# Conditional residual convolution block with attention-mixed weights for 32 batch items

A Trainium2 kernel in raw Bass, and a series of changes to it. Each change is traced through the code, then its result is given.

A small network of matmuls and `Gelu` activations feeds a softmax, whose weights mix K = 8 kernels per layer into `a0_all` and `a23_all`. The Tensor engine multiplies the two halves of `a23_all` into `m_all`, and the sync queue sends `a0_all` and `m_all` through DRAM to replicate them by phase. For each of 32 batch items the Tensor engine then runs a pointwise layer into `aux_ps`, a grouped nine-tap convolution into `cv_ps`, and the merged output layer into `aux_ps`, or into `cv_ps` for the last item. Operands are split into high and low float32r parts by the Scalar, Vector and GpSimd engines, and each product of split operands is the sum of three matmuls. Every order between engines and DMA queues comes from explicit semaphore waits, and most buffers of the batch loop alternate between two copies.

## The inputs

The reference program's inputs, by name, type and shape:

~~~text
x: float32 [32, 128, 2048]
cond_128: float32 [32, 128]
fside_S_0: float32 [128]
L0_cond_W0: float32 [128, 128]
L0_cond_b0: float32 [128]
L0_cond_W1: float32 [128, 128]
L0_cond_b1: float32 [128]
L0_cond_W2: float32 [128, 8]
L0_cond_b2: float32 [8]
L0_cond_weight: float32 [8, 128, 128, 1]
L0_cond_bias_k: float32 [8, 128]
L1_cond_weight: float32 [128, 32, 9]
L1_cond_c_weight: float32 [128, 128]
L2_cond_W0: float32 [128, 128]
L2_cond_b0: float32 [128]
L2_cond_W1: float32 [128, 128]
L2_cond_b1: float32 [128]
L2_cond_W2: float32 [128, 8]
L2_cond_b2: float32 [8]
L2_cond_weight: float32 [8, 128, 128, 1]
L2_cond_bias_k: float32 [8, 128]
L3_cond_W0: float32 [128, 128]
L3_cond_b0: float32 [128]
L3_cond_W1: float32 [128, 128]
L3_cond_b1: float32 [128]
L3_cond_W2: float32 [128, 8]
L3_cond_b2: float32 [8]
L3_cond_weight: float32 [8, 128, 128, 1]
L3_cond_bias_k: float32 [8, 128]
~~~

## The kernel

This version passes the check below.

~~~python
import itertools
from contextlib import ExitStack
import concourse.bass as bass
from concourse import mybir
F32 = mybir.dt.float32
F32R = mybir.dt.float32r
ALU = mybir.AluOpType
ACT = mybir.ActivationFunctionType
AX_X = mybir.AxisListType.X
P = 128
B = 32
L = 2048
K = 8
PH = 4
G = 4
CG = P // G
T = L // PH
TAPS = 9
SHIFTS = 3
TAPMATS = SHIFTS * PH
NL = 3
OG = 16
NOG = P // OG
HO = OG // 2
HALF_ROWS = P // 2
ROUND = 2
ROUNDS = NOG // ROUND
MIXES = NL * ROUNDS
DMA = 16
PAIR = 2
QUAD = 4
HALVES = 2
PER = PH // HALVES
YBUFS = 4
CONV_A = 18
LAG = 3
LAST_WAIT = 5
N_COND, N_W0, N_B0, N_B1 = 0, B, B + NL * P, B + NL * P + NL
N_W1 = N_B1 + NL
N_W2 = N_W1 + NL * P
N_B2 = N_W2 + NL * K
N_ONES = N_B2 + K
NB = NL * B
NET_COLS = N_ONES + NB
def half_rows(h):
    return slice(HALF_ROWS * h, HALF_ROWS * (h + 1))
def rows(g):
    return slice(CG * g, CG * (g + 1))
def wait(eng, semaphore, value):
    if value > 0:
        eng.wait_ge(semaphore, value)
def cond_resid_kernel(nc, x, net, consts, mix, bias, conv, c_weight, w3, out):
    with ExitStack() as ctx:
        def sb(name, shape, dt=F32):
            return ctx.enter_context(nc.sbuf_tensor(name, shape, dt))
        def sem(name):
            return ctx.enter_context(nc.semaphore(name))
        def two(name, shape, dt=F32):
            return [sb(f"{name}{j}", shape, dt) for j in range(2)]
        x_sb = two("x_sb", [P, G, T])
        x_hi = two("x_hi", [P, PER, T], F32R)
        x_lo = two("x_lo", [P, PER, T], F32R)
        x1_hi = two("x1_hi", [P, PH, T + 2], F32R)
        x1_lo = two("x1_lo", [P, PH, T + 2], F32R)
        x2_hi = two("x2_hi", [P, G, T], F32R)
        x2_lo = two("x2_lo", [P, G, T], F32R)
        y_all = sb("y_all", [P, YBUFS, PER, T])
        a0_hi = two("a0_hi", [P, G, P], F32R)
        a0_lo = two("a0_lo", [P, G, P], F32R)
        m_hi = two("m_hi", [P, G, P], F32R)
        m_lo = two("m_lo", [P, G, P], F32R)
        a0_rep = sb("a0_rep", [P, 2, G, PAIR, P])
        m_rep = sb("m_rep", [P, 2, G, PAIR, P])
        a0_all = sb("a0_all", [P, B, P])
        m_all = sb("m_all", [P, B, P])
        conv_hi = sb("conv_hi", [P, TAPMATS, P], F32R)
        conv_lo = sb("conv_lo", [P, TAPMATS, P], F32R)
        c0_all = sb("c0_all", [P, B])
        d_all = sb("d_all", [P, B, G])
        e_all = sb("e_all", [P, B])
        consts_sb = sb("consts_sb", [P, P + OG + HO + G + CG])
        eye_sb, diagonal_sb = consts_sb[:, 0:P], consts_sb[:, P:P + OG]
        mask_sb = consts_sb[:, P + OG:P + OG + HO]
        fside_sb, eye32_sb = consts_sb[:, P + OG + HO:P + OG + HO + G], consts_sb[:, P + OG + HO + G:]
        a0_dram = nc.dram_tensor("a0_pairs", [B // PAIR, P, PAIR * P], F32).ap()
        m_dram = nc.dram_tensor("m_pairs", [B // PAIR, P, PAIR * P], F32).ap()
        conv_f = sb("conv_f", [P, TAPMATS, P])
        cw_sb = sb("cw_sb", [P, G, P])
        bias_sb = sb("bias_sb", [K, NL, P])
        att3_sb = sb("att3_sb", [P, B])
        hid0 = sb("hid0", [P, NL, B])
        hid1 = sb("hid1", [P, NL, B])
        lmax = sb("lmax", [NB, 1])
        lsub = sb("lsub", [NB, K])
        lexp = sb("lexp", [NB, K])
        lsum = sb("lsum", [NB, 1])
        linv = sb("linv", [NB, 1])
        exps = sb("exps", [NB, 2, K, HO])
        inverses = sb("inverses", [NB, NB])
        att_hi = sb("att_hi", [P, NL, B], F32R)
        att_t = sb("att_t", [K, NL, B])
        c2_att = sb("c2_att", [P, NOG, B])
        def by_og(flat, at):
            return flat[:, at:at + NOG * P].rearrange("p (g m) -> p g m", g=NOG)
        m_flat = m_all[:].rearrange("p n m -> p (n m)")
        mix_f = [by_og(m_flat, NOG * P * n) for n in range(NL)]
        mix_diagonal = [m_flat[:, NOG * P * n:NOG * P * n + NOG * (P + OG)].rearrange(
            "p (g m) -> p g m", g=NOG)[:, :, 0:OG] for n in range(NL)]
        bias2_rows = by_og(a0_rep[:].rearrange("p s g k m -> p (s g k m)"), NOG * P)[0:K]
        rep_flat = m_rep[:].rearrange("p s g k m -> p (s g k m)")
        net_sb = rep_flat[:, 0:NET_COLS]
        w3_sb = by_og(rep_flat, NOG * P)
        x2_flat = [[b[:].rearrange("p g t -> p (g t)") for b in pair] for pair in (x2_hi, x2_lo)]
        mix_parts = [[by_og(x2_flat[half][n // 2], NOG * P * (n % 2)) for half in range(2)] for n in range(NL)]
        def by_batch(flat, at):
            return flat[:, at:at + B * HO].rearrange("p (b o) -> p b o", b=B)
        spread = [[by_batch(b[:].rearrange("p j m -> p (j m)"), 0) for b in (conv_hi, conv_lo)]]
        spread += [[by_batch(x2_flat[half][1], NOG * P + B * HO * n) for half in range(2)] for n in range(NL - 1)]
        a23_all = [y_all[:].rearrange("p s q t -> p (s q t)").rearrange("p (n m) -> p n m", n=B), m_all]
        cond_sb = net_sb[:, N_COND:N_COND + B]
        w0_sb = net_sb[:, N_W0:N_W0 + NL * P].rearrange("p (n m) -> p n m", n=NL)
        w1_sb = net_sb[:, N_W1:N_W1 + NL * P].rearrange("p (n m) -> p n m", n=NL)
        w2_sb = net_sb[:, N_W2:N_W2 + NL * K].rearrange("p (n k) -> p n k", n=NL)
        b2_sb, ones_sb = net_sb[0:NL, N_B2:N_B2 + K], net_sb[0:NL, N_ONES:N_ONES + NB]
        b0_sb, b1_sb = net_sb[:, N_B0:N_B0 + NL], net_sb[:, N_B1:N_B1 + NL]
        def banks(name, n):
            return ctx.enter_context(nc.psum_tensor(name, [P, n, T], F32))
        cv_ps = banks("cv_ps", G)
        aux_ps = banks("aux_ps", G)
        net_loaded = sem("net_loaded")
        net2_loaded = sem("net2_loaded")
        consts_loaded = sem("consts_loaded")
        mix_loaded = [sem(f"mix_loaded{n}") for n in range(NL)]
        bias_loaded = sem("bias_loaded")
        conv_loaded = sem("conv_loaded")
        e_loaded = sem("e_loaded")
        x_loaded = [sem(f"x_loaded{j}") for j in range(2)]
        x_first = [sem(f"x_first{j}") for j in range(2)]
        a0_rep_loaded = [sem(f"a0_rep_loaded{j}") for j in range(2)]
        m_rep_loaded = [sem(f"m_rep_loaded{j}") for j in range(2)]
        stored = [sem(f"stored{j}") for j in range(YBUFS)]
        a0_saved = [sem(f"a0_saved{j}") for j in range(2)]
        m_saved = [sem(f"m_saved{j}") for j in range(2)]
        chain = sem("chain")
        pool_chain = sem("pool_chain")
        h_made = [sem(f"h{n}_made") for n in range(2)]
        gelus = [sem(f"gelus{n}") for n in range(2)]
        logits_made = sem("logits_made")
        logits_less_max = sem("logits_less_max")
        exp_done = sem("exp_done")
        exps_ready = sem("exps_ready")
        linv_made = sem("linv_made")
        inverses_made = sem("inverses_made")
        att_made = sem("att_made")
        att_split = sem("att_split")
        att3_ready = sem("att3_ready")
        att_t_made = sem("att_t_made")
        att_t_ready = sem("att_t_ready")
        spread_hi = [sem(f"spread_hi{n}") for n in range(NL)]
        spread_lo = [sem(f"spread_lo{n}") for n in range(NL)]
        mix_split = [sem(f"mix_split{n}") for n in range(NL)]
        mix_made = sem("mix_made")
        mix_eyed = [sem(f"mix_eyed{n}") for n in range(NL)]
        mix_out_v = sem("mix_out_v")
        mix_out_a = sem("mix_out_a")
        c_made = sem("c_made")
        bias_out = sem("bias_out")
        c2_att_ready = sem("c2_att_ready")
        e_made = sem("e_made")
        e_out = sem("e_out")
        m_made = sem("m_made")
        m_out = sem("m_out")
        zero_cols = sem("zero_cols")
        conv_split = sem("conv_split")
        a0_split = sem("a0_split")
        m_split = sem("m_split")
        x_hi_done = sem("x_hi_done")
        x_lo_done = sem("x_lo_done")
        l0_done = sem("l0_done")
        x1_hi_done = sem("x1_hi_done")
        x1_lo_done = sem("x1_lo_done")
        conv_done = sem("conv_done")
        x2_hi_done = sem("x2_hi_done")
        x2_lo_done = sem("x2_lo_done")
        y_done = sem("y_done")
        y_out = sem("y_out")
        last_out = sem("last_out")
        prep_ps = [cv_ps[:, 2, :], cv_ps[:, 3, :], cv_ps[:, 0, :], cv_ps[:, 1, :]]
        RING = len(prep_ps)
        def mix_bank(n, half):
            return prep_ps[(2 * n + half) % RING]
        def mix_columns(n, half):
            layer, j = n // ROUNDS, ROUND * OG * (n % ROUNDS)
            to = a0_all if layer == 0 else a23_all[layer - 1]
            return to[:, :, j:j + ROUND * OG].rearrange("p b (g h o) -> p h g b o", g=ROUND, h=2)[:, half]
        h_ps = [[cv_ps[:, h, 0:B]] + [aux_ps[:, 2 + h, B * n:B * (n + 1)] for n in range(NL - 1)] for h in range(2)]
        logits_ps = cv_ps[:, 2, 0:K]
        d_ps = aux_ps[:, 3, 96:96 + G * B].rearrange("p (g n) -> p g n", g=G)
        c2_ps = aux_ps[:, 3, 256:256 + NOG * B].rearrange("p (g n) -> p g n", g=NOG)
        c0_ps = aux_ps[:, 2, 256:256 + B]
        att_ps = aux_ps[:, 0, 0:NB].rearrange("p (n b) -> p n b", b=B)
        att_lo_ps = aux_ps[:, 0, 128:128 + NB].rearrange("p (n b) -> p n b", b=B)
        att_t_ps = aux_ps[0:K, 1, 0:NB].rearrange("k (n b) -> k n b", b=B)
        QUAD_RING = RING - 1
        e_ps = prep_ps[QUAD_RING][:, 0:B]
        block = ctx.enter_context(nc.Block())
        @block.sync
        def _(sp):
            def load_half(n, h):
                sp.dma_start(x_sb[n % 2][:, PER * h:PER * (h + 1)],
                             x[n, :, PER * h:PER * (h + 1), :]).then_inc(x_first[h], DMA)
            def load(n):
                wait(sp, x_lo_done, HALVES * (n - 1))
                sp.dma_start(x_sb[n % 2][:], x[n]).then_inc(x_loaded[n % 2], DMA)
            def save(src, scratch, first, last, saved):
                sp.dma_start(scratch[first:last].rearrange("q p x -> p q x"),
                             src[:, PAIR * first:PAIR * last, :].rearrange("p (q n) m -> p q (n m)",
                                                                           n=PAIR)).then_inc(saved, DMA)
            def replicate(scratch, dst, loaded, pair, phases):
                for p in phases:
                    sp.dma_start(dst[rows(p), pair % 2].rearrange("c g n m -> c g (n m)"),
                                 scratch[pair].rearrange("(g c) x -> c g x", g=G)).then_inc(loaded[pair % 2], DMA)
            def replicate_a0(pair, phases):
                if pair < B // PAIR:
                    sp.wait_ge(a0_saved[min(pair, 1)], DMA)
                    wait(sp, a0_split, 2 * PAIR * (pair - 1))
                    replicate(a0_dram, a0_rep, a0_rep_loaded, pair, phases)
            def replicate_m(pair, phases):
                if pair < B // PAIR:
                    sp.wait_ge(m_saved[min(PAIR * pair // QUAD, 1)], DMA)
                    wait(sp, m_split, 2 * PAIR * (pair - 1))
                    replicate(m_dram, m_rep, m_rep_loaded, pair, phases)
            def store_last(p):
                k = HALVES * (B - 1) + p // PER
                if p % 2 == 0:
                    sp.wait_ge(y_out, PH * (B - 1) + p // 2 + 1)
                else:
                    sp.wait_ge(last_out, p // 2 + 1)
                sp.dma_start(out[B - 1, :, p, :], y_all[:, k % YBUFS, p % PER]).then_inc(stored[k % YBUFS], DMA)
            def store(n, h):
                k = HALVES * n + h
                sp.wait_ge(y_out, PH * n + PER * (h + 1))
                sp.dma_start(out[n, :, PER * h:PER * (h + 1), :], y_all[:, k % YBUFS]).then_inc(stored[k % YBUFS], DMA)
            sp.dma_start(net_sb[:, :N_W1], net[:, :N_W1]).then_inc(net_loaded, DMA)
            sp.dma_start(net_sb[:, N_W1:], net[:, N_W1:]).then_inc(net2_loaded, DMA)
            sp.dma_start(consts_sb[:], consts).then_inc(consts_loaded, DMA)
            for n in range(1, NL):
                sp.dma_start(mix_f[n], mix[:, n]).then_inc(mix_loaded[n], DMA)
            sp.dma_start(cw_sb[:], c_weight).then_inc(bias_loaded, DMA)
            sp.dma_start(bias_sb[:], bias[:, :NL * P].rearrange("k (n m) -> k n m", n=NL)).then_inc(bias_loaded, DMA)
            load_half(0, 0)
            load_half(0, 1)
            sp.dma_start(conv_f[:], conv).then_inc(conv_loaded, DMA)
            sp.dma_start(bias2_rows, bias[:, NL * P:].rearrange("k (g m) -> k g m", g=NOG)).then_inc(e_loaded, DMA)
            sp.dma_start(w3_sb, w3).then_inc(e_loaded, DMA)
            load(1)
            sp.wait_ge(mix_out_v, ROUNDS)
            sp.wait_ge(mix_out_a, ROUNDS)
            save(a0_all, a0_dram, 0, 1, a0_saved[0])
            replicate_a0(0, range(PH))
            save(a0_all, a0_dram, 1, B // PAIR, a0_saved[1])
            load(2)
            sp.wait_ge(c_made, 1)
            replicate_a0(1, range(PH))
            sp.wait_ge(m_out, 1)
            save(m_all, m_dram, 0, QUAD // PAIR, m_saved[0])
            sp.wait_ge(e_made, 1)
            sp.wait_ge(bias_out, 2)
            replicate_m(0, range(PH))
            load(3)
            sp.wait_ge(m_out, B // QUAD)
            save(m_all, m_dram, QUAD // PAIR, B // PAIR, m_saved[1])
            for n in range(B):
                part = range(PER * (n % 2), PER * (n % 2 + 1))
                replicate_a0(n // 2 + 2, part)
                replicate_m(n // 2 + 1, part)
                if n + 4 < B:
                    load(n + 4)
                if 0 <= n - 1 < B - 1:
                    store(n - 1, 0)
                    store(n - 1, 1)
            for p in range(PH):
                store_last(p)
            for j in range(YBUFS):
                parts = HALVES * B // YBUFS + (j in [(HALVES * (B - 1) + h) % YBUFS for h in range(HALVES)])
                sp.wait_ge(stored[j], DMA * parts)
        @block.tensor
        def _(pe):
            def hidden(layer, n):
                pe.wait_ge(net2_loaded if layer else net_loaded, DMA)
                if layer:
                    pe.wait_ge(gelus[0], n + 1)
                w, a = (w1_sb[:, n, :], hid0[:, n, :]) if layer else (w0_sb[:, n, :], cond_sb)
                pe.matmul(h_ps[layer][n], w, a, start=True, stop=True).then_inc(h_made[layer], 1)
            def logits():
                pe.matmul(logits_ps[0:NB], ones_sb, b2_sb, start=True, stop=False, skip_group_check=True)
                for n in range(NL):
                    pe.wait_ge(gelus[1], n + 1)
                    mm = pe.matmul(logits_ps[rows(n)], hid1[:, n, :], w2_sb[:, n, :], start=False, stop=True,
                                   skip_group_check=True)
                mm.then_inc(logits_made, 1)
            def attention():
                pe.wait_ge(exps_ready, 1)
                pe.wait_ge(inverses_made, 1)
                pe.matmul(att_ps.rearrange("p n b -> p (n b)"), exps[:].rearrange("q h k o -> q (h k o)"),
                          inverses[:], start=True, stop=True).then_inc(att_made, 1)
                pe.matmul(att_t_ps.rearrange("k n b -> k (n b)"), lexp[:], inverses[:], start=True,
                          stop=True).then_inc(att_t_made, 1)
            def warm(n):
                for _ in range(n):
                    pe.matmul(prep_ps[RING - 1][:, 0:P], w0_sb[:, 0, :], w0_sb[:, 1, :], start=True, stop=True)
            def bias_d():
                pe.wait_ge(bias_loaded, 2 * DMA)
                for g in range(G):
                    pe.matmul(d_ps[:, g, :], cw_sb[:, g, :], cond_sb, start=True, stop=True)
            def mixture(n):
                layer, j = n // ROUNDS, n % ROUNDS
                wait(pe, mix_out_v, n - 1)
                wait(pe, mix_out_a, n - 1)
                (w_hi, w_lo), (a_hi, a_lo) = mix_parts[layer], spread[layer]
                for k, (w, a) in enumerate(((w_hi, a_hi), (w_lo, a_hi), (w_hi, a_lo))):
                    if j == 0:
                        pe.wait_ge(mix_split[layer], min(k, 1) + 1)
                        pe.wait_ge((spread_hi, spread_lo)[k // 2][layer], 1)
                    for i in range(ROUND):
                        for h in range(2):
                            mm = pe.matmul(mix_bank(n, h)[:, B * HO * i:B * HO * (i + 1)],
                                           w[half_rows(h), ROUND * j + i, :],
                                           a[half_rows(h)].rearrange("p b o -> p (b o)"), start=(k == 0 and i == 0),
                                           stop=(k == 2), skip_group_check=True)
                mm.then_inc(mix_made, 1)
            def quad_product(m):
                if m == 0:
                    pe.wait_ge(mix_out_v, MIXES)
                    pe.wait_ge(mix_out_a, MIXES)
                wait(pe, m_out, m + 1 - QUAD_RING)
                for k in range(QUAD):
                    n = QUAD * m + k
                    mm = pe.matmul(prep_ps[m % QUAD_RING][:, P * k:P * (k + 1)], a23_all[0][:, n, :],
                                   a23_all[1][:, n, :], start=True, stop=True)
                mm.then_inc(m_made, 1)
            def bias_0():
                pe.wait_ge(att_t_ready, 1)
                pe.matmul(c0_ps, bias_sb[:, 0, :], att_t[:, 0, :], start=True, stop=True)
            def bias_2(groups):
                pe.wait_ge(e_loaded, 2 * DMA)
                for g in groups:
                    mm = pe.matmul(c2_ps[:, g, :], bias2_rows[:, g, :], att_t[:, 1, :], start=True, stop=True)
                return mm
            def bias_e(groups):
                if 0 in groups:
                    pe.wait_ge(c2_att_ready, 1)
                    for n in range(1, NL):
                        pe.matmul(e_ps, bias_sb[:, n, :], att_t[:, n, :], start=(n == 1), stop=False)
                for g in groups:
                    mm = pe.matmul(e_ps, w3_sb[:, g, :], c2_att[:, g, :], start=False, stop=(g == NOG - 1))
                return mm
            def layer0_steps(n, p):
                if n == 0 and p == 0:
                    pe.wait_ge(spread_lo[NL - 1], 1)
                    pe.wait_ge(att_t_ready, 1)
                    pe.wait_ge(c2_att_ready, 1)
                    pe.wait_ge(bias_out, 2)
                pe.wait_ge(a0_split, 2 * (n + 1))
                wait(pe, y_out, PH * (n - 3) + p + 1)
                i, steps = 0, 3 * G
                for g in range(G):
                    h = g // PER
                    if g % PER == 0:
                        pe.wait_ge(x_lo_done, HALVES * n + h + 1)
                    for w, a in ((a0_hi, x_hi), (a0_lo, x_hi), (a0_hi, x_lo)):
                        mm = pe.matmul(aux_ps[:, p, :], w[n % 2][rows(p), g, :], a[h][rows(p), g % PER, :],
                                       start=(i == 0), stop=(i == steps - 1))
                        i += 1
                        if i == steps:
                            mm.then_inc(l0_done, 1)
                        yield
            def conv_steps(n, g):
                if n == 0 and g == 0:
                    pe.wait_ge(conv_split, 2)
                    pe.wait_ge(zero_cols, 4)
                    pe.wait_ge(m_out, B // QUAD)
                    pe.wait_ge(e_out, 1)
                pe.wait_ge(x1_lo_done, PH * (n + 1))
                wait(pe, x2_lo_done, PH * (n - 1) + g + 1)
                i, steps = 0, 3 * TAPMATS
                for j in range(TAPMATS):
                    s, q = j // PH, j % PH
                    for w, a in ((conv_hi, x1_hi), (conv_lo, x1_hi), (conv_hi, x1_lo)):
                        mm = pe.matmul(cv_ps[:, g, :], w[rows(g), j, :], a[n % 2][rows(g), q, s:s + T],
                                       start=(i == 0), stop=(i == steps - 1))
                        i += 1
                        if i == steps:
                            mm.then_inc(conv_done, 1)
                        yield
            def out_bank(n, p):
                return (cv_ps if n == B - 1 else aux_ps)[:, p, :]
            def out_steps(n, p):
                pe.wait_ge(m_split, 2 * (n + 1))
                pe.wait_ge(x2_lo_done, PH * (n + 1))
                if n + 2 < B:
                    pe.wait_ge(x1_lo_done, PH * (n + 2) + p + 1)
                elif n + 2 == B:
                    pe.wait_ge(y_out, PH * (n - 1) + p + 1)
                i, steps = 0, 3 * G
                for g in range(G):
                    for w, a in ((m_hi, x2_hi), (m_lo, x2_hi), (m_hi, x2_lo)):
                        mm = pe.matmul(out_bank(n, p), w[n % 2][rows(p), g, :], a[n % 2][rows(p), g, :],
                                       start=(i == 0), stop=(i == steps - 1))
                        i += 1
                        if i == steps:
                            mm.then_inc(y_done, 1)
                        yield
            def lane(g):
                for _ in range(LAG * g):
                    yield
                for n in range(B - 1):
                    yield from layer0_steps(n + 1, g)
                    conv = conv_steps(n, g)
                    if 0 < n < B - 2:
                        yield from itertools.islice(conv, CONV_A)
                        yield from out_steps(n - 1, g)
                    yield from conv
                yield from out_steps(B - 3, g)
                yield from conv_steps(B - 1, g)
                yield from out_steps(B - 2, g)
                for _ in range(LAST_WAIT - LAG * g):
                    yield
                yield from out_steps(B - 1, g)
            def in_turn(quads):
                while sum([next(q, True) is None for q in quads]):
                    pass
            for n in range(NL):
                hidden(0, n)
            for n in range(NL):
                hidden(1, n)
            logits()
            warm(4)
            attention()
            warm(1)
            for n in range(MIXES):
                mixture(n)
            bias_d()
            quad_product(0)
            bias_0()
            bias_2(range(0, 4))
            quad_product(1)
            bias_2(range(4, NOG)).then_inc(c_made, 1)
            quad_product(2)
            quad_product(3)
            in_turn([layer0_steps(0, p) for p in range(PH)])
            quad_product(4)
            bias_e(range(0, 4))
            quad_product(5)
            bias_e(range(4, NOG)).then_inc(e_made, 1)
            quad_product(6)
            quad_product(7)
            in_turn([lane(g) for g in range(G)])
        @block.scalar
        def _(act):
            def gelu(layer, n):
                bias, to = ((b0_sb, hid0), (b1_sb, hid1))[layer]
                act.wait_ge(h_made[layer], NL if n else 1)
                nc.scalar.activation(to[:, n, :], h_ps[layer][n], ACT.Gelu, bias=bias[:, n:n + 1]).then_inc(gelus[layer], 1)
            def mix_evacuate(n):
                act.wait_ge(mix_made, n + 1)
                nc.scalar.activation(mix_columns(n, 1),
                                     mix_bank(n, 1).rearrange("p (g b o) -> p g b o", g=ROUND, b=B),
                                     ACT.Identity).then_inc(mix_out_a, 1)
            act.dma_start(mix_f[0], mix[:, 0]).then_inc(mix_loaded[0], DMA)
            for layer in range(2):
                for n in range(NL):
                    gelu(layer, n)
            act.wait_ge(logits_less_max, 1)
            nc.scalar.activation(lexp[:], lsub[:], ACT.Exp).then_inc(exp_done, 1)
            act.wait_ge(exp_done, 1)
            nc.scalar.activation(exps[:], lexp[:].unsqueeze(1).unsqueeze(3).to_broadcast([NB, 2, K, HO]),
                                 ACT.Identity).then_inc(exps_ready, 1)
            act.wait_ge(consts_loaded, DMA)
            act.wait_ge(linv_made, 1)
            nc.scalar.activation(inverses[:], eye_sb[0:NB, 0:NB], ACT.Identity,
                                 scale=linv[:]).then_inc(inverses_made, 1)
            def split_x_hi(h):
                act.wait_ge(x_first[h], DMA)
                nc.scalar.activation(x_hi[h][:], x_sb[0][:, PER * h:PER * (h + 1)], ACT.Identity).then_inc(x_hi_done, 1)
            def split_mix_hi(n):
                act.wait_ge(mix_eyed[n], 1)
                nc.scalar.activation(mix_parts[n][0], mix_f[n], ACT.Identity).then_inc(mix_split[n], 1)
            def x1_out(n):
                for p in range(PH):
                    act.wait_ge(l0_done, PH * n + p + 1)
                    nc.scalar.activation(x1_hi[n % 2][:, p, 1:T + 1], aux_ps[:, p, :], ACT.Identity,
                                         bias=c0_all[:, n:n + 1]).then_inc(x1_hi_done, 1)
            def x2_out(n):
                for g in range(G):
                    act.wait_ge(conv_done, PH * n + g + 1)
                    nc.scalar.activation(x2_hi[n % 2][:, g, :], cv_ps[:, g, :], ACT.Identity,
                                         bias=d_all[:, n, g:g + 1]).then_inc(x2_hi_done, 1)
            def evacuate_y(n, phases=range(PH)):
                for p in phases:
                    k = HALVES * n + p // PER
                    if p % PER == 0:
                        wait(act, stored[k % YBUFS], DMA * (k // YBUFS))
                    act.wait_ge(y_done, PH * n + p + 1)
                    bank = cv_ps if n == B - 1 else aux_ps
                    nc.scalar.activation(y_all[:, k % YBUFS, p % PER, :], bank[:, p, :], ACT.Identity,
                                         bias=e_all[:, n:n + 1]).then_inc(y_out, 1)
            def m_evacuate(m):
                act.wait_ge(m_made, m + 1)
                nc.scalar.activation(m_all[:, QUAD * m:QUAD * (m + 1), :].rearrange("p n m -> p (n m)"),
                                     prep_ps[m % QUAD_RING], ACT.Identity).then_inc(m_out, 1)
            split_mix_hi(1)
            split_mix_hi(2)
            for n in range(MIXES):
                mix_evacuate(n)
            split_x_hi(0)
            split_x_hi(1)
            for m in range(4):
                m_evacuate(m)
            act.wait_ge(bias_out, 2)
            x1_out(0)
            for m in range(4, B // QUAD):
                m_evacuate(m)
            act.wait_ge(e_out, 1)
            for n in range(B):
                if 0 < n:
                    x2_out(n - 1)
                if n + 1 < B:
                    x1_out(n + 1)
                if 0 < n < B - 2:
                    evacuate_y(n - 1)
            evacuate_y(B - 3)
            x2_out(B - 1)
            evacuate_y(B - 2)
            evacuate_y(B - 1, range(0, PH, 2))
        @block.gpsimd
        def _(pool):
            for j in range(2):
                for buf in (x1_hi[j], x1_lo[j]):
                    nc.gpsimd.memset(buf[:, :, 0:T + 2:T + 1].bitcast(F32), 0.0).then_inc(zero_cols, 1)
            def add_identity(n):
                pool.wait_ge(mix_loaded[n], DMA)
                nc.gpsimd.tensor_tensor(mix_diagonal[n], mix_diagonal[n],
                                        diagonal_sb.unsqueeze(1).to_broadcast([P, NOG, OG]),
                                        ALU.add).then_inc(mix_eyed[n], 1)
            def split_mix_lo(n):
                pool.wait_ge(mix_eyed[n], 1)
                pool.wait_ge(mix_split[n], 1)
                nc.gpsimd.tensor_tensor(mix_parts[n][1], mix_f[n], mix_parts[n][0].bitcast(F32),
                                        ALU.subtract).then_inc(mix_split[n], 1)
            def split_a0(n):
                pair = n // PAIR
                src = a0_rep[:, pair % 2, :, n % PAIR, :]
                pool.wait_ge(a0_rep_loaded[pair % 2], DMA * PH * (pair // 2 + 1))
                wait(pool, l0_done, PH * (n - 1))
                nc.gpsimd.tensor_copy(a0_hi[n % 2][:], src).then_inc(a0_split, 1)
                pool.wait_ge(a0_split, 2 * n + 1)
                nc.gpsimd.tensor_tensor(a0_lo[n % 2][:], src, a0_hi[n % 2][:].bitcast(F32),
                                        ALU.subtract).then_inc(a0_split, 1)
            def split_m(n):
                pair = n // PAIR
                src = m_rep[:, pair % 2, :, n % PAIR, :]
                pool.wait_ge(m_rep_loaded[pair % 2], DMA * PH * (pair // 2 + 1))
                wait(pool, y_done, PH * (n - 1))
                nc.gpsimd.tensor_copy(m_hi[n % 2][:], src).then_inc(m_split, 1)
                pool.wait_ge(m_split, 2 * n + 1)
                nc.gpsimd.tensor_tensor(m_lo[n % 2][:], src, m_hi[n % 2][:].bitcast(F32),
                                        ALU.subtract).then_inc(m_split, 1)
            pool.wait_ge(consts_loaded, DMA)
            add_identity(0)
            add_identity(1)
            split_mix_lo(0)
            add_identity(2)
            split_mix_lo(1)
            split_mix_lo(2)
            pool.wait_ge(conv_loaded, DMA)
            for q in range(PH):
                centre = conv_f[:, PH + q, rows(q)]
                nc.gpsimd.tensor_tensor(centre, centre, eye32_sb, ALU.add).then_inc(pool_chain, 1)
            pool.wait_ge(pool_chain, PH)
            pool.wait_ge(mix_made, ROUNDS)
            nc.gpsimd.tensor_copy(conv_hi[:], conv_f[:]).then_inc(conv_split, 1)
            pool.wait_ge(conv_split, 1)
            nc.gpsimd.tensor_tensor(conv_lo[:], conv_f[:], conv_hi[:].bitcast(F32), ALU.subtract).then_inc(conv_split, 1)
            split_a0(0)
            split_a0(1)
            for n in range(B):
                if n + 2 < B:
                    split_a0(n + 2)
                split_m(n)
        @block.vector
        def _(dve):
            steps = [0]
            def after(ins):
                steps[0] += 1
                ins.then_inc(chain, 1)
                dve.wait_ge(chain, steps[0])
            def mix_evacuate(n):
                dve.wait_ge(mix_made, n + 1)
                nc.vector.tensor_copy(mix_columns(n, 0),
                                      mix_bank(n, 0).rearrange("p (g b o) -> p g b o", g=ROUND,
                                                               b=B)).then_inc(mix_out_v, 1)
            def split_x_lo(n, h):
                dve.wait_ge(x_hi_done, HALVES * n + h + 1)
                nc.vector.tensor_tensor(x_lo[h][:], x_sb[n % 2][:, PER * h:PER * (h + 1)], x_hi[h][:].bitcast(F32),
                                        ALU.subtract).then_inc(x_lo_done, 1)
            def split_x(n, h):
                dve.wait_ge(x_loaded[n % 2], DMA * ((n + 1) // 2 if n % 2 else n // 2))
                wait(dve, l0_done, PH * n)
                nc.vector.tensor_copy(x_hi[h][:], x_sb[n % 2][:, PER * h:PER * (h + 1)]).then_inc(x_hi_done, 1)
                split_x_lo(n, h)
            def x1_out(n):
                for p in range(PH):
                    dve.wait_ge(x1_hi_done, PH * n + p + 1)
                    nc.vector.scalar_tensor_tensor(x1_lo[n % 2][:, p, 1:T + 1], aux_ps[:, p, :], c0_all[:, n:n + 1],
                                                   x1_hi[n % 2][:, p, 1:T + 1].bitcast(F32), ALU.add,
                                                   ALU.subtract).then_inc(x1_lo_done, 1)
            def x2_out(n):
                for g in range(G):
                    dve.wait_ge(x2_hi_done, PH * n + g + 1)
                    nc.vector.scalar_tensor_tensor(x2_lo[n % 2][:, g, :], cv_ps[:, g, :], d_all[:, n, g:g + 1],
                                                   x2_hi[n % 2][:, g, :].bitcast(F32), ALU.add,
                                                   ALU.subtract).then_inc(x2_lo_done, 1)
            def spread_part(layer, half):
                src = (att_ps, att_lo_ps)[half][:, layer, :]
                nc.vector.tensor_tensor(spread[layer][half], src.unsqueeze(2).to_broadcast([P, B, HO]),
                                        mask_sb.unsqueeze(1).to_broadcast([P, B, HO]),
                                        ALU.mult).then_inc((spread_hi, spread_lo)[half][layer], 1)
            dve.wait_ge(mix_eyed[0], 1)
            nc.vector.tensor_copy(mix_parts[0][0], mix_f[0]).then_inc(mix_split[0], 1)
            dve.wait_ge(logits_made, 1)
            after(nc.vector.tensor_reduce(lmax[:], logits_ps[0:NB], AX_X, ALU.max))
            nc.vector.tensor_tensor(lsub[:], logits_ps[0:NB], lmax[:].to_broadcast([NB, K]),
                                    ALU.subtract).then_inc(logits_less_max, 1)
            dve.wait_ge(exp_done, 1)
            after(nc.vector.tensor_reduce(lsum[:], lexp[:], AX_X, ALU.add))
            nc.vector.reciprocal(linv[:], lsum[:]).then_inc(linv_made, 1)
            dve.wait_ge(consts_loaded, DMA)
            dve.wait_ge(att_made, 1)
            spread_part(0, 0)
            nc.vector.tensor_copy(att_hi[:], att_ps).then_inc(att_split, 1)
            dve.wait_ge(att_split, 1)
            nc.vector.tensor_tensor(att_lo_ps, att_ps, att_hi[:].bitcast(F32), ALU.subtract).then_inc(att_split, 1)
            dve.wait_ge(att_split, 2)
            spread_part(0, 1)
            spread_part(1, 0)
            spread_part(1, 1)
            nc.vector.tensor_copy(att3_sb[:], att_ps[:, 2, :]).then_inc(att3_ready, 1)
            dve.wait_ge(att_t_made, 1)
            nc.vector.tensor_copy(att_t[:], att_t_ps).then_inc(att_t_ready, 1)
            mix_evacuate(0)
            spread_part(2, 0)
            mix_evacuate(1)
            spread_part(2, 1)
            for n in range(2, MIXES):
                mix_evacuate(n)
            split_x_lo(0, 0)
            split_x_lo(0, 1)
            dve.wait_ge(c_made, 1)
            nc.vector.tensor_copy(c0_all[:], c0_ps).then_inc(bias_out, 1)
            nc.vector.tensor_tensor(d_all[:].rearrange("p n g -> p g n"), d_ps,
                                    fside_sb.unsqueeze(2).to_broadcast([P, G, B]), ALU.add).then_inc(bias_out, 1)
            dve.wait_ge(att3_ready, 1)
            nc.vector.tensor_tensor(c2_att[:], c2_ps, att3_sb[:].unsqueeze(1).to_broadcast([P, NOG, B]),
                                    ALU.mult).then_inc(c2_att_ready, 1)
            dve.wait_ge(e_made, 1)
            nc.vector.tensor_copy(e_all[:], e_ps).then_inc(e_out, 1)
            dve.wait_ge(bias_out, 2)
            x1_out(0)
            split_x(1, 0)
            split_x(1, 1)
            for n in range(B + 1):
                if 0 < n:
                    x2_out(n - 1)
                if n + 1 < B:
                    x1_out(n + 1)
                if n + 2 < B:
                    split_x(n + 2, 0)
                    split_x(n + 2, 1)
            for p in range(1, PH, 2):
                k = HALVES * (B - 1) + p // PER
                dve.wait_ge(stored[k % YBUFS], DMA * (k // YBUFS))
                dve.wait_ge(y_done, PH * (B - 1) + p + 1)
                nc.vector.tensor_scalar(y_all[:, k % YBUFS, p % PER, :], cv_ps[:, p, :], e_all[:, B - 1:B], None,
                                        ALU.add).then_inc(last_out, 1)
_INS = ["x", "net", "consts", "mix", "bias", "conv", "c_weight", "w3"]
def kernel(**inputs):
    import numpy as np
    import concourse.bacc as bacc
    from concourse.bass_utils import run_bass_kernel_spmd
    a = {n: np.asarray(v) for n, v in inputs.items()}
    layers = ("L0", "L2", "L3")
    def stack(name, axis):
        return np.stack([a[f"{n}_cond_{name}"] for n in layers], axis=axis)
    taps = a["L1_cond_weight"].reshape(G, CG, CG, TAPS)
    conv = np.zeros((G, CG, SHIFTS, PH, PH, CG), np.float32)
    for s in range(SHIFTS):
        for q in range(PH):
            for p in range(PH):
                k = PH * (s - 1) + q - p + TAPS // 2
                if 0 <= k < TAPS:
                    conv[:, :, s, q, p, :] = taps[:, :, :, k].transpose(0, 2, 1)
    def by_phase(m):
        m = m.reshape(m.shape[0], G, 1, CG)
        return np.broadcast_to(m, (m.shape[0], G, PH, CG)).reshape(m.shape[0], G, P)
    def by_columns(m):
        return m.reshape(K, NOG, 2, HO, P).transpose(2, 0, 3, 1, 4).reshape(P, NOG, P)
    w = [a[f"{n}_cond_weight"][..., 0] for n in layers]
    laid = {
        "x": a["x"].reshape(B, G, CG, T, PH).transpose(0, 4, 2, 1, 3).reshape(B, P, G, T),
        "net": np.concatenate([a["cond_128"].T, stack("W0", 1).reshape(P, NL * P), stack("b0", 1), stack("b1", 1),
                               stack("W1", 1).reshape(P, NL * P), stack("W2", 1).reshape(P, NL * K),
                               np.concatenate([np.concatenate([stack("b2", 0), np.eye(NL, dtype=np.float32).repeat(B, 1)],
                                                              axis=1),
                                               np.zeros((P - NL, K + NB), np.float32)])], axis=1),
        "consts": np.concatenate([np.eye(P, dtype=np.float32), np.eye(OG, dtype=np.float32).reshape(2, 1, HO, OG).repeat(K, 1).reshape(P, OG),
                                  np.tile(np.eye(HO, dtype=np.float32), (2 * K, 1)),
                                  by_phase(a["fside_S_0"].reshape(1, P))[0].T,
                                  np.tile(np.eye(CG, dtype=np.float32), (G, 1))], axis=1),
        "mix": np.stack([by_columns(w[0]), by_columns(w[1].transpose(0, 2, 1)), by_columns(w[2])], axis=1),
        "bias": np.concatenate([stack("bias_k", 1).reshape(K, NL * P), np.broadcast_to(
            a["L2_cond_bias_k"].reshape(K, NOG, 2, 1, HO), (K, NOG, 2, K, HO)).reshape(K, NOG * P)], axis=1),
        "w3": by_columns(w[2].transpose(0, 2, 1)),
        "conv": conv.reshape(P, TAPMATS, P),
        "c_weight": by_phase(a["L1_cond_c_weight"].T),
    }
    nc = bacc.Bacc("TRN2", target_bir_lowering=False, num_devices=1)
    arrays, args = {}, []
    for name in _INS:
        v = np.ascontiguousarray(laid[name])
        arrays[f"in_{name}_dram"] = v
        args.append(nc.dram_tensor(f"in_{name}_dram", v.shape, mybir.dt.from_np(v.dtype), kind="ExternalInput").ap())
    args.append(nc.dram_tensor("out_dram", (B, P, PH, T), F32, kind="ExternalOutput").ap())
    cond_resid_kernel(nc, *args)
    got = run_bass_kernel_spmd(nc, [arrays], core_ids=[0]).results[0]["out_dram"]
    return np.ascontiguousarray(got.transpose(0, 1, 3, 2)).reshape(B, P, L)
~~~

## The check

Each version is built for the chip and then run in the instruction-level simulator with its race detector on. The run must end, and the outputs must be finite and agree with the reference within bounds. A version can fail by a data race (a PSUM bank conflict among them), a semaphore race, a deadlock, NaN or inf, wrong values, a read of memory that it has not written, or a refusal by the build. The simulator fills memory that was never written with NaN and refuses most reads of bytes that still belong to an earlier tile.

## Change 1, to the kernel above

~~~diff
--- before.py
+++ after.py
@@ -187,17 +187,18 @@
         last_out = sem("last_out")
         prep_ps = [cv_ps[:, 2, :], cv_ps[:, 3, :], cv_ps[:, 0, :], cv_ps[:, 1, :]]
         RING = len(prep_ps)
+        MIX_RING = 3
         def mix_bank(n, half):
-            return prep_ps[(2 * n + half) % RING]
+            return (*prep_ps, aux_ps[:, 2, :], aux_ps[:, 3, :])[2 * (n % MIX_RING) + half]
         def mix_columns(n, half):
             layer, j = n // ROUNDS, ROUND * OG * (n % ROUNDS)
             to = a0_all if layer == 0 else a23_all[layer - 1]
             return to[:, :, j:j + ROUND * OG].rearrange("p b (g h o) -> p h g b o", g=ROUND, h=2)[:, half]
-        h_ps = [[cv_ps[:, h, 0:B]] + [aux_ps[:, 2 + h, B * n:B * (n + 1)] for n in range(NL - 1)] for h in range(2)]
+        h_ps = [[cv_ps[:, h, 0:B]] + [aux_ps[:, 2 * h + n, 0:B] for n in range(NL - 1)] for h in range(2)]
         logits_ps = cv_ps[:, 2, 0:K]
-        d_ps = aux_ps[:, 3, 96:96 + G * B].rearrange("p (g n) -> p g n", g=G)
+        d_ps = aux_ps[:, 1, 128:128 + G * B].rearrange("p (g n) -> p g n", g=G)
         c2_ps = aux_ps[:, 3, 256:256 + NOG * B].rearrange("p (g n) -> p g n", g=NOG)
-        c0_ps = aux_ps[:, 2, 256:256 + B]
+        c0_ps = aux_ps[:, 1, 256:256 + B]
         att_ps = aux_ps[:, 0, 0:NB].rearrange("p (n b) -> p n b", b=B)
         att_lo_ps = aux_ps[:, 0, 128:128 + NB].rearrange("p (n b) -> p n b", b=B)
         att_t_ps = aux_ps[0:K, 1, 0:NB].rearrange("k (n b) -> k n b", b=B)
@@ -243,6 +244,7 @@
                 sp.dma_start(out[n, :, PER * h:PER * (h + 1), :], y_all[:, k % YBUFS]).then_inc(stored[k % YBUFS], DMA)
             sp.dma_start(net_sb[:, :N_W1], net[:, :N_W1]).then_inc(net_loaded, DMA)
             sp.dma_start(net_sb[:, N_W1:], net[:, N_W1:]).then_inc(net2_loaded, DMA)
+            sp.dma_start(mix_f[0], mix[:, 0]).then_inc(mix_loaded[0], DMA)
             sp.dma_start(consts_sb[:], consts).then_inc(consts_loaded, DMA)
             for n in range(1, NL):
                 sp.dma_start(mix_f[n], mix[:, n]).then_inc(mix_loaded[n], DMA)
@@ -311,12 +313,13 @@
                     pe.matmul(prep_ps[RING - 1][:, 0:P], w0_sb[:, 0, :], w0_sb[:, 1, :], start=True, stop=True)
             def bias_d():
                 pe.wait_ge(bias_loaded, 2 * DMA)
+                pe.wait_ge(att_t_ready, 1)
                 for g in range(G):
                     pe.matmul(d_ps[:, g, :], cw_sb[:, g, :], cond_sb, start=True, stop=True)
             def mixture(n):
                 layer, j = n // ROUNDS, n % ROUNDS
-                wait(pe, mix_out_v, n - 1)
-                wait(pe, mix_out_a, n - 1)
+                wait(pe, mix_out_v, n + 1 - MIX_RING)
+                wait(pe, mix_out_a, n + 1 - MIX_RING)
                 (w_hi, w_lo), (a_hi, a_lo) = mix_parts[layer], spread[layer]
                 for k, (w, a) in enumerate(((w_hi, a_hi), (w_lo, a_hi), (w_hi, a_lo))):
                     if j == 0:
@@ -340,7 +343,6 @@
                                    a23_all[1][:, n, :], start=True, stop=True)
                 mm.then_inc(m_made, 1)
             def bias_0():
-                pe.wait_ge(att_t_ready, 1)
                 pe.matmul(c0_ps, bias_sb[:, 0, :], att_t[:, 0, :], start=True, stop=True)
             def bias_2(groups):
                 pe.wait_ge(e_loaded, 2 * DMA)
@@ -437,12 +439,11 @@
             logits()
             warm(4)
             attention()
-            warm(1)
             for n in range(MIXES):
                 mixture(n)
             bias_d()
+            bias_0()
             quad_product(0)
-            bias_0()
             bias_2(range(0, 4))
             quad_product(1)
             bias_2(range(4, NOG)).then_inc(c_made, 1)
@@ -460,7 +461,7 @@
         def _(act):
             def gelu(layer, n):
                 bias, to = ((b0_sb, hid0), (b1_sb, hid1))[layer]
-                act.wait_ge(h_made[layer], NL if n else 1)
+                act.wait_ge(h_made[layer], n + 1)
                 nc.scalar.activation(to[:, n, :], h_ps[layer][n], ACT.Gelu, bias=bias[:, n:n + 1]).then_inc(gelus[layer], 1)
             def mix_evacuate(n):
                 act.wait_ge(mix_made, n + 1)
@@ -521,12 +522,13 @@
             x1_out(0)
             for m in range(4, B // QUAD):
                 m_evacuate(m)
-            act.wait_ge(e_out, 1)
             for n in range(B):
                 if 0 < n:
                     x2_out(n - 1)
                 if n + 1 < B:
                     x1_out(n + 1)
+                if n == 1:
+                    act.wait_ge(e_out, 1)
                 if 0 < n < B - 2:
                     evacuate_y(n - 1)
             evacuate_y(B - 3)
@@ -663,12 +665,12 @@
             dve.wait_ge(att3_ready, 1)
             nc.vector.tensor_tensor(c2_att[:], c2_ps, att3_sb[:].unsqueeze(1).to_broadcast([P, NOG, B]),
                                     ALU.mult).then_inc(c2_att_ready, 1)
-            dve.wait_ge(e_made, 1)
-            nc.vector.tensor_copy(e_all[:], e_ps).then_inc(e_out, 1)
             dve.wait_ge(bias_out, 2)
             x1_out(0)
             split_x(1, 0)
             split_x(1, 1)
+            dve.wait_ge(e_made, 1)
+            nc.vector.tensor_copy(e_all[:], e_ps).then_inc(e_out, 1)
             for n in range(B + 1):
                 if 0 < n:
                     x2_out(n - 1)
~~~

The change gives the mixtures a ring of three bank pairs, moves `h_ps`, `d_ps` and `c0_ps`, adds a sync-queue load of `mix_f[0]`, and shifts several waits. Two things are to be checked: whether `att_t_ps` has been copied out of bank 1 of `aux_ps` before `bias_d` writes there, and whether every DMA into `mix_f[0]` has landed when `add_identity(0)` passes its wait on `mix_loaded[0]`.

`att_t_ps` is `aux_ps[0:K, 1, 0:NB]`, and `d_ps` now takes columns 128 to 255 of the same bank. The Vector engine's `nc.vector.tensor_copy(att_t[:], att_t_ps)` adds 1 to `att_t_ready` when it completes, and `bias_d` runs `pe.wait_ge(att_t_ready, 1)` ahead of its four matmuls. The read ends before the write, so this place holds.

`mix_f[0]` is columns 0 to 1023 of `m_all`. The sync queue issues `sp.dma_start(mix_f[0], mix[:, 0])`, and the Scalar engine still opens with `act.dma_start(mix_f[0], mix[:, 0])`. Neither waits for the other. Each adds 16 to `mix_loaded[0]`, 32 in all, while `add_identity(0)` waits for 16.

The Trainium skill's page "DMA: Bandwidth & Descriptors" says that only a waited completion semaphore orders two DMAs, and that two in flight on one semaphore can fill a count before the earlier one has fully landed. The two writes of `m_all` are therefore unordered, and a late one can wipe out the identity already added to the diagonal. This is a data race.

Verdict: it fails with a data race.

Result: the version failed with a data race.

~~~text
RaceCondition: Single-core race (core 0)
WRITE(m_all) without proper synchronization with prior op WRITE(m_all) that updates mix_loaded0 to 16, but this WRITE only waited on mix_loaded0 >= 0. Both are SDMA packets (numbered per (queue, engine) ring, over the whole run, in the order their producers registered them): prior is packets on HWDGE queue of Activation (qActDynamicHW) engines 0,1,2,3,4,5,6,7,8,9,10,11,12,13,14,15 (#0 on engine 0); current is packets on HWDGE queue of SP (qSPDynamicHW) engines 0,1,2,3,4,5,6,7,8,9,10,11,12,13,14,15 (#2 on engine 0): different DMA queues, and nothing but a waited semaphore orders packets across  [cut]
[cut]
~~~

## Change 2, to the kernel above

This one passes the check and is taken as given; a later change starts from it.

~~~diff
--- before.py
+++ after.py
@@ -187,17 +187,18 @@
         last_out = sem("last_out")
         prep_ps = [cv_ps[:, 2, :], cv_ps[:, 3, :], cv_ps[:, 0, :], cv_ps[:, 1, :]]
         RING = len(prep_ps)
+        MIX_RING = 3
         def mix_bank(n, half):
-            return prep_ps[(2 * n + half) % RING]
+            return (*prep_ps, aux_ps[:, 2, :], aux_ps[:, 3, :])[2 * (n % MIX_RING) + half]
         def mix_columns(n, half):
             layer, j = n // ROUNDS, ROUND * OG * (n % ROUNDS)
             to = a0_all if layer == 0 else a23_all[layer - 1]
             return to[:, :, j:j + ROUND * OG].rearrange("p b (g h o) -> p h g b o", g=ROUND, h=2)[:, half]
-        h_ps = [[cv_ps[:, h, 0:B]] + [aux_ps[:, 2 + h, B * n:B * (n + 1)] for n in range(NL - 1)] for h in range(2)]
+        h_ps = [[cv_ps[:, h, 0:B]] + [aux_ps[:, 2 * h + n, 0:B] for n in range(NL - 1)] for h in range(2)]
         logits_ps = cv_ps[:, 2, 0:K]
-        d_ps = aux_ps[:, 3, 96:96 + G * B].rearrange("p (g n) -> p g n", g=G)
+        d_ps = aux_ps[:, 1, 128:128 + G * B].rearrange("p (g n) -> p g n", g=G)
         c2_ps = aux_ps[:, 3, 256:256 + NOG * B].rearrange("p (g n) -> p g n", g=NOG)
-        c0_ps = aux_ps[:, 2, 256:256 + B]
+        c0_ps = aux_ps[:, 1, 256:256 + B]
         att_ps = aux_ps[:, 0, 0:NB].rearrange("p (n b) -> p n b", b=B)
         att_lo_ps = aux_ps[:, 0, 128:128 + NB].rearrange("p (n b) -> p n b", b=B)
         att_t_ps = aux_ps[0:K, 1, 0:NB].rearrange("k (n b) -> k n b", b=B)
@@ -243,6 +244,7 @@
                 sp.dma_start(out[n, :, PER * h:PER * (h + 1), :], y_all[:, k % YBUFS]).then_inc(stored[k % YBUFS], DMA)
             sp.dma_start(net_sb[:, :N_W1], net[:, :N_W1]).then_inc(net_loaded, DMA)
             sp.dma_start(net_sb[:, N_W1:], net[:, N_W1:]).then_inc(net2_loaded, DMA)
+            sp.dma_start(mix_f[0], mix[:, 0]).then_inc(mix_loaded[0], DMA)
             sp.dma_start(consts_sb[:], consts).then_inc(consts_loaded, DMA)
             for n in range(1, NL):
                 sp.dma_start(mix_f[n], mix[:, n]).then_inc(mix_loaded[n], DMA)
@@ -315,8 +317,8 @@
                     pe.matmul(d_ps[:, g, :], cw_sb[:, g, :], cond_sb, start=True, stop=True)
             def mixture(n):
                 layer, j = n // ROUNDS, n % ROUNDS
-                wait(pe, mix_out_v, n - 1)
-                wait(pe, mix_out_a, n - 1)
+                wait(pe, mix_out_v, n + 1 - MIX_RING)
+                wait(pe, mix_out_a, n + 1 - MIX_RING)
                 (w_hi, w_lo), (a_hi, a_lo) = mix_parts[layer], spread[layer]
                 for k, (w, a) in enumerate(((w_hi, a_hi), (w_lo, a_hi), (w_hi, a_lo))):
                     if j == 0:
@@ -340,7 +342,6 @@
                                    a23_all[1][:, n, :], start=True, stop=True)
                 mm.then_inc(m_made, 1)
             def bias_0():
-                pe.wait_ge(att_t_ready, 1)
                 pe.matmul(c0_ps, bias_sb[:, 0, :], att_t[:, 0, :], start=True, stop=True)
             def bias_2(groups):
                 pe.wait_ge(e_loaded, 2 * DMA)
@@ -437,12 +438,11 @@
             logits()
             warm(4)
             attention()
-            warm(1)
             for n in range(MIXES):
                 mixture(n)
             bias_d()
+            bias_0()
             quad_product(0)
-            bias_0()
             bias_2(range(0, 4))
             quad_product(1)
             bias_2(range(4, NOG)).then_inc(c_made, 1)
@@ -460,14 +460,13 @@
         def _(act):
             def gelu(layer, n):
                 bias, to = ((b0_sb, hid0), (b1_sb, hid1))[layer]
-                act.wait_ge(h_made[layer], NL if n else 1)
+                act.wait_ge(h_made[layer], n + 1)
                 nc.scalar.activation(to[:, n, :], h_ps[layer][n], ACT.Gelu, bias=bias[:, n:n + 1]).then_inc(gelus[layer], 1)
             def mix_evacuate(n):
                 act.wait_ge(mix_made, n + 1)
                 nc.scalar.activation(mix_columns(n, 1),
                                      mix_bank(n, 1).rearrange("p (g b o) -> p g b o", g=ROUND, b=B),
                                      ACT.Identity).then_inc(mix_out_a, 1)
-            act.dma_start(mix_f[0], mix[:, 0]).then_inc(mix_loaded[0], DMA)
             for layer in range(2):
                 for n in range(NL):
                     gelu(layer, n)
@@ -521,12 +520,13 @@
             x1_out(0)
             for m in range(4, B // QUAD):
                 m_evacuate(m)
-            act.wait_ge(e_out, 1)
             for n in range(B):
                 if 0 < n:
                     x2_out(n - 1)
                 if n + 1 < B:
                     x1_out(n + 1)
+                if n == 1:
+                    act.wait_ge(e_out, 1)
                 if 0 < n < B - 2:
                     evacuate_y(n - 1)
             evacuate_y(B - 3)
@@ -663,12 +663,12 @@
             dve.wait_ge(att3_ready, 1)
             nc.vector.tensor_tensor(c2_att[:], c2_ps, att3_sb[:].unsqueeze(1).to_broadcast([P, NOG, B]),
                                     ALU.mult).then_inc(c2_att_ready, 1)
-            dve.wait_ge(e_made, 1)
-            nc.vector.tensor_copy(e_all[:], e_ps).then_inc(e_out, 1)
             dve.wait_ge(bias_out, 2)
             x1_out(0)
             split_x(1, 0)
             split_x(1, 1)
+            dve.wait_ge(e_made, 1)
+            nc.vector.tensor_copy(e_all[:], e_ps).then_inc(e_out, 1)
             for n in range(B + 1):
                 if 0 < n:
                     x2_out(n - 1)
~~~

## Change 3, on top of change 2

~~~diff
--- before.py
+++ after.py
@@ -313,6 +313,7 @@
                     pe.matmul(prep_ps[RING - 1][:, 0:P], w0_sb[:, 0, :], w0_sb[:, 1, :], start=True, stop=True)
             def bias_d():
                 pe.wait_ge(bias_loaded, 2 * DMA)
+                pe.wait_ge(att_t_ready, 1)
                 for g in range(G):
                     pe.matmul(d_ps[:, g, :], cw_sb[:, g, :], cond_sb, start=True, stop=True)
             def mixture(n):
~~~

The change makes the Tensor engine wait for `att_t_ready` in `bias_d`, ahead of the matmuls into `d_ps`. Two things are to be checked: whether `att_t_ready` can reach 1 without any work that the Tensor engine issues after that wait, and whether the Vector engine's read of `att_t_ps` is over before `d_ps` is written in the same bank.

`att_t_ready` is raised by `nc.vector.tensor_copy(att_t[:], att_t_ps)`, after a wait for `att_t_made`. The second matmul of `attention` raises that count, and `attention` is issued before every `mixture` and before `bias_d`. Ahead of the copy the Vector engine waits on `mix_eyed[0]`, `logits_made`, `exp_done`, `consts_loaded`, `att_made` and its own counts. These come from loads, from GpSimd and Scalar work that needs no mixture, and from `logits` and `attention`. Its first wait on `mix_made` follows the copy. The count reaches 1 without anything behind the new wait, so no circle forms.

`att_t_ps` is partitions 0 to 7, columns 0 to 95 of `aux_ps` bank 1, and `d_ps` is columns 128 to 255 of that bank. The count rises when the copy completes, and no other line reads `att_t_ps`. The wait stands before the first matmul into `d_ps`, so the read is over by then. `bias_0` follows on the same queue and is covered too. The Vector engine reads `d_ps` and `c0_ps` only after `c_made`, which the last `bias_2` matmul raises.

Verdict: it passes the check.

Result: the version passed the check.

## Change 4, on top of change 3

~~~diff
--- before.py
+++ after.py
@@ -521,13 +521,12 @@
             x1_out(0)
             for m in range(4, B // QUAD):
                 m_evacuate(m)
+            act.wait_ge(e_out, 1)
             for n in range(B):
                 if 0 < n:
                     x2_out(n - 1)
                 if n + 1 < B:
                     x1_out(n + 1)
-                if n == 1:
-                    act.wait_ge(e_out, 1)
                 if 0 < n < B - 2:
                     evacuate_y(n - 1)
             evacuate_y(B - 3)
~~~

The change moves the Scalar engine's wait on `e_out` from inside the batch loop, at `n == 1`, to just before the loop. Two things are to be checked: whether the Vector engine can reach its copy into `e_all` without any work that the Scalar engine does after the wait, and whether `e_all` is written before `evacuate_y(0)` reads it.

The copy into `e_all` follows `x1_out(0)`, `split_x(1, 0)`, `split_x(1, 1)` and the wait on `e_made` in the Vector stream. `x1_out(0)` needs `x1_hi_done` at 1 to 4, which the Scalar engine's own `x1_out(0)` raises ahead of the moved wait. The two splits need `x_loaded[1]` at 16, from `load(1)`, and `l0_done` at 4, from `layer0_steps(0, p)`.

`e_made` comes from the second `bias_e`, issued after `quad_product(4)` and `quad_product(5)`. Those wait for `m_out` at 2 and 3, and the Scalar engine supplies 4 counts before `x1_out(0)`. Its remaining `m_evacuate` calls, 4 to 7, also stand ahead of the wait, and `quad_product(7)` needs only `m_out` at 5. Nothing behind the wait is needed, so no circle forms.

`e_out` rises when `nc.vector.tensor_copy(e_all[:], e_ps)` completes. `evacuate_y(0)` is issued at `n == 1` inside the loop, on the queue that has already passed `act.wait_ge(e_out, 1)`. `e_all` is complete when its column 0 is read as the bias.

Verdict: it passes the check.

Result: the version passed the check.
